# A change to a kernel

A Trainium2 kernel in raw Bass for eight cores. Each change is traced through the code before it is run; then its result is given, and at the end why.

## The inputs

From the reference program:

~~~python
kernel_name = 'mk_adj_preln_d2_adj_r2_b9fc50'
~~~

The reference program's inputs, by name, type and shape, before any split over the cores:

~~~text
x: float32 [8, 1024, 128]
adj: float32 [8, 1024, 1024]
L0_gnn_fc_w: float32 [128, 1024]
L0_gnn_fc_b: float32 [1024]
L0_gnn_q_w: float32 [128, 1]
L0_gnn_q_b: float32 [1]
L0_gnn_k_w: float32 [128, 1]
L0_gnn_k_b: float32 [1]
L0_gnn_fp_w: float32 [1024, 128]
L0_gnn_fp_b: float32 [128]
L1_gnn_w_se: float32 [3, 128]
L1_gnn_b_se: float32 [3]
L1_gnn_conv1_w: float32 [128, 128, 1]
L1_gnn_bn1_g: float32 [128]
L1_gnn_bn1_b: float32 [128]
L1_gnn_bn1_m: float32 [128]
L1_gnn_bn1_v: float32 [128]
L1_gnn_conv2_w: float32 [128, 128, 17]
L1_gnn_bn2_g: float32 [128]
L1_gnn_bn2_b: float32 [128]
L1_gnn_bn2_m: float32 [128]
L1_gnn_bn2_v: float32 [128]
L1_gnn_w_msg: float32 [128, 128]
L1_gnn_b_msg: float32 [128]
L1_gnn_w_ih: float32 [384, 256]
L1_gnn_b_ih: float32 [384]
L1_gnn_w_hh: float32 [384, 128]
L1_gnn_b_hh: float32 [384]
~~~

## The kernel

This version passes the check below. Parts that the changes do not touch are left out, as marked.

~~~python
import math
from contextlib import ExitStack
import numpy as np
import concourse.bass as bass
from concourse import mybir
F32 = mybir.dt.float32
F32R = mybir.dt.float32r
ALU = mybir.AluOpType
ACT = mybir.ActivationFunctionType
AX = mybir.AxisListType
CORES = 8
P = 128
N, D, H, S = 1024, 128, 8, 3
T = N // P
HALF = N // 2
QUARTER = N // 4
W = D + 1
TAPS = 17
PAD = TAPS // 2
EPS = 1e-5
SLOPE = 0.01
HALF_C = math.exp(30.0)
HALF_SPAN = (1.0 - SLOPE) / 2
WARM_UP = (18, 4)
RING = 16
R_ROWS = 2
PARTS = ((0, 5), (5, T))
FIRST_PARTS = ((0, T // 2), (T // 2, T))
JOBS = [(0, *part) for part in FIRST_PARTS] + [(h, 0, T) for h in range(1, H - 2)] + [(h, *part) for part in PARTS for h in (H - 2, H - 1)]
JOB_OF_HEAD = [[job[0] for job in JOBS].index(h) for h in range(H)]
JOBS_DONE = (len(JOBS) - 2, len(JOBS))
ROWS_PROD, ROWS_SQ_N, ROWS_SQ_M = (0, 4), (32, 2), (64, 2)
FEATURES = 96
SIDE_ROWS = 4 * S + 4
Q_HI, Q_LO = 4 * S + 2, 4 * S + 3
SIDE = 32
MSG_COLS = D + S
MSG_GROUPS = (((0, 3, 0), (3, 5, 1)), ((5, 8, 2),))
VEC = {}
# ... lines 40 to 44 left out
VEC_COLS = _at
VEC_FIRST = VEC["fp_b"][0]
KQ = 2 * H
KQ_WIDE = P // 2
LATE = {"w_msg": (0, D), "conv1": (D, 2 * D), "w_dist": (2 * D, 2 * D + FEATURES),
        "w_hh": (2 * D + FEATURES, 2 * D + FEATURES + 3 * D)}
LATE_COLS = 2 * D + FEATURES + 3 * D
RAW_COLS = TAPS * D + 6 * D
def build(nc, x, adj_t_in, fc_t_in, fp_in, vecs_in, late_in, raw_in, out, r_dram):
    with ExitStack() as ctx:
        def sb(name, shape, dt=F32):
            return ctx.enter_context(nc.sbuf_tensor(name, shape, dt))
        def sem(name):
            return ctx.enter_context(nc.semaphore(name))
        with nc.sbuf_tensor("ring", [P, RING, N], F32) as ring, nc.sbuf_tensor("adj_t", [P, T, N], F32) as adj_t, \
                nc.sbuf_tensor("x_in", [P, T, D], F32) as x_in, nc.sbuf_tensor("h0", [P, T, D], F32) as h0:
# ... lines 61 to 69 left out
        with nc.sbuf_tensor("values0", [P, T, W], F32) as values0, nc.sbuf_tensor("values1", [P, T, W], F32) as values1:
# ... lines 71 to 73 left out
        with nc.sbuf_tensor("values2", [P, T, W], F32) as values2, nc.sbuf_tensor("values3", [P, T, W], F32) as values3:
            pass
        dist_l, dist_r = sb("dist_l", [P, T * W], F32R)[:, 0:N], sb("dist_r", [P, T * W], F32R)[:, 0:N]
        values += [values2, values3]
        with nc.sbuf_tensor("r_row0", [P, N], F32) as r_row0:
            pass
        feat = sb("feat", [P, 4 * SIDE, T], F32R)
# ... lines 81 to 109 left out
        with nc.sbuf_tensor("fc_t", [P, H, D], F32) as fc_t, nc.sbuf_tensor("fp", [P, H, D], F32) as fp:
# ... lines 111 to 151 left out
        def vec(name):
            return vecs[:, VEC[name][0]:VEC[name][1]]
        ident, bn = vec("ident"), vec("bn").rearrange("p (l v) -> p l v", l=2)
        b_gate_in = vec("b_gate").rearrange("p (s g) -> p s g", s=2)
        b_dist, dist_scale, minus_lo = vec("b_dist"), vec("dist_scale"), vec("minus_lo")
        w_msg, conv1_w, w_dist, w_hh = (late[:, a:b] for a, b in (LATE["w_msg"], LATE["conv1"], LATE["w_dist"],
                                                                 LATE["w_hh"]))
        banks = ctx.enter_context(nc.psum_tensor("banks", [P, 8, HALF], F32))
        def bank_pair(i):
            return banks[:, i:i + 2, :].rearrange("p c n -> p (c n)")
        o_ps = [banks[:, 0:3, :], banks[:, 3:6, :]]
        slot_b = bank_pair(6)
        q0_ps = bank_pair(1)
        w_kq_ps, bias_ps = banks[:, 5, :].rearrange("p (h c) -> p h c", h=H), banks[:, 4, 0:H]
        w_first_ps = banks[:, 0, 0:2 * D]
        kt_ps, km_ps = banks[0:H, 0, 2 * P:3 * P], banks[:, 0, 3 * P:3 * P + H]
        kqv_ps = banks[:, 3:6, 0:3 * (KQ + D)].rearrange("p b (k c) -> p b k c", k=3)
        rt_ps = banks[0:H * T, 5, 3 * P:4 * P]
        w_rest_ps, bout_ps = slot_b[:, 0:(H - 2) * D], slot_b[:, (H - 2) * D:(H - 1) * D]
        b_coord_ps = slot_b[:, (H - 1) * D:(H - 1) * D + S]
        h1_turn_ps = [banks[:, 6:8, :].rearrange("p c n -> p (c n)")[:, 0:5 * P], banks[:, 0, 0:3 * P]]
        conv1_ps, turned_ps = bank_pair(4), bank_pair(1)
        msg_banks = [banks[:, b, 0:3 * MSG_COLS].rearrange("p (k c) -> p k c", k=3) for b in (6, 7, 1)]
        conv2_ps = [banks[:, 3, :], banks[:, 0, :]]
        dist_ps = [bank_pair(1), bank_pair(4)]
        x1_turn_ps, nmp_ps = bank_pair(6), bank_pair(6)
        gate_h_ps, gate_r_ps = bank_pair(1), bank_pair(4)
        gate_n_ps = [banks[:, 0, :], banks[:, 3, :]]
        gate_z_pieces = [(slice(0, HALF), banks[:, 6, :]), (slice(HALF, HALF + QUARTER), banks[:, 7, 0:QUARTER]),
                         (slice(HALF + QUARTER, N), banks[:, 1, 0:QUARTER])]
        def first_values(t):
            return kqv_ps[:, t // 3, t % 3, KQ:]
        def o_block(j, i):
            return o_ps[j % 2][:, i // 3, (i % 3) * W:(i % 3 + 1) * W]
        x_loaded = [sem(f"x_loaded{i}") for i in range(2)]
# ... lines 187 to 197 left out
        bn_step, bias_ready = sem("bn_step"), sem("bias_ready")
# ... lines 199 to 215 left out
        rden_ready, head_added, y_ready = sem("rden_ready"), sem("head_added"), sem("y_ready")
        x_half_ready, y_tanh_ready, x1_ready = sem("x_half_ready"), sem("y_tanh_ready"), sem("x1_ready")
        h1_turned, h1_t_ready = sem("h1_turned"), sem("h1_t_ready")
        h1_biased_ready = sem("h1_biased_ready")
        x1_turned, x1_t_ready = sem("x1_turned"), sem("x1_t_ready")
        w_msg_dist_ready, b_diag_ready, b_coord_product = sem("w_msg_dist_ready"), sem("b_diag_ready"), sem("b_coord_product")
        b_msg_dist_ready, feat_clear = sem("b_msg_dist_ready"), sem("feat_clear")
        feat_lo_ready = sem("feat_lo_ready")
        squares_ready, sq_ready, feat_hi_ready, feat_ready = sem("squares_ready"), sem("sq_ready"), sem("feat_hi_ready"), sem("feat_ready")
        feat_turned, dist_ready = sem("feat_turned"), sem("dist_ready")
        conv1_product, conv_raw_ready = sem("conv1_product"), sem("conv_raw_ready")
        conv_filled, conv_hi_ready, conv_lo_ready = sem("conv_filled"), sem("conv_hi_ready"), sem("conv_lo_ready")
        msg_product, msg_added, msg_ready = sem("msg_product"), sem("msg_added"), sem("msg_ready")
# ... lines 229 to 242 left out
        out_stored = [sem(f"out_stored{i}") for i in range(3)]
        def block(buf, t):
            return buf[:, t * P:(t + 1) * P]
        def half(buf, i):
            return buf[:, i * HALF:(i + 1) * HALF]
        def tile_slot(j, t):
            return (T * j + t) % RING
        def token_columns(part):
            return slice(PARTS[part][0] * P, PARTS[part][1] * P)
        def pieces(part):
            a, b = PARTS[part][0] * P, PARTS[part][1] * P
            cuts = [a] + [c for c in (HALF,) if a < c < b] + [b]
            return [slice(c, d) for c, d in zip(cuts, cuts[1:])]
        LN_PARTS = (((0, 4), (4, T)), PARTS)
        LATE_TAPS = 4
        def values_done(h, t):
            if h < 2:
                return T * h + t + 1
            return T * 2 * (h // 2) + T * (t // (T // 2)) + 2 * (t % (T // 2)) + h % 2 + 1
        blk = ctx.enter_context(nc.Block())
        def load_x(eng, part):
            span = slice(*LN_PARTS[0][part])
            eng.dma_start(x_in[:, span, :], x[:, span, :]).then_inc(x_loaded[part], 16)
        @blk.sync
        def _(sp):
            load_x(sp, 0)
            sp.dma_start(vecs[:, 0:VEC_FIRST], vecs_in[:, 0:VEC_FIRST]).then_inc(vecs_loaded[0], 16)
# ... lines 270 to 283 left out
            for i, (cols, _) in enumerate(gate_z_pieces):
                sp.wait_ge(out_ready, i + 1)
                sp.dma_start(out[:, cols], out_t[:, cols]).then_inc(out_stored[i], 16)
            for i in range(len(gate_z_pieces)):
                sp.wait_ge(out_stored[i], 16)
        @blk.gpsimd
        def _(pool):
            pool.memset(ones[:, :], 1.0).then_inc(consts_ready, 1)
            pool.memset(minus_half[:, :], -0.5).then_inc(consts_ready, 1)
            def rstd(layer, part):
                s, span = ln[layer], slice(*LN_PARTS[layer][part])
                pool.wait_ge(s["s_mv"], part + 1)
                pool.tensor_scalar(s["var"][:, span], s["mv"][:, span, 1], EPS, None, ALU.add).then_inc(s["s_var"], 1)
                pool.wait_ge(s["s_var"], part + 1)
                pool.tensor_tensor(s["rstd"][:, span], s["var"][:, span], minus_half[:, span], ALU.pow)\
                    .then_inc(s["s_rstd"], 1)
# ... lines 300 to 309 left out
            pool.tensor_copy(w_msg_dist[:, 0:D], w_msg)
            pool.tensor_copy(w_msg_dist[:, D:MSG_COLS], w_dist[:, 0:S]).then_inc(w_msg_dist_ready, 1)
            rstd(1, 0)
            pool.wait_ge(tile_filled, T * JOBS_DONE[0])
            pool.wait_ge(tile_filled, T * len(JOBS))
            pool.tensor_scalar(feat[:, :, :], ones[:, 0:T][:, None, :].to_broadcast([P, 4 * SIDE, T]), 0.0, None, ALU.mult)\
# ... lines 316 to 320 left out
            rstd(1, 1)
            pool.wait_ge(h1_t_ready, 2)
            pool.tensor_copy(h1_hi[:, 0:N], h1_t[:, :]).then_inc(h1_hi_ready, 1)
            pool.wait_ge(h1_hi_ready, 1)
            pool.tensor_tensor(h1_lo[:, 0:N], h1_t[:, :], h1_hi[:, 0:N].bitcast(F32), ALU.subtract).then_inc(h1_split, 1)
        @blk.tensor
        def _(pe):
# ... lines 328 to 332 left out
            def turn_h0(part):
                pe.wait_ge(ln[0]["s_out"], part + 1)
                pe.wait_ge(h0_act_ready, part + 1)
                for t in range(*LN_PARTS[0][part]):
                    last = pe.transpose(block(slot_b, t), h0[:, t, :], ident)
                last.then_inc(h0_turned, 1)
            def score_bias():
                pe.wait_ge(kq_sum_rep_ready, 1)
                pe.matmul(bias_ps, kq_sum_rep[:, :], vec("fcb"), start=True, stop=True).then_inc(bias_product, 1)
            def first_value_weights():
                pe.wait_ge(fp_loaded, 16)
                for h in range(2):
                    last = pe.matmul(block(w_first_ps, h), fc_t[:, h, :], fp[:, h, :], start=True, stop=True)
                last.then_inc(w_product, 1)
            def other_value_weights():
                pe.wait_ge(values_ready, 2 * T)
                for h in range(2, H):
                    last = pe.matmul(block(w_rest_ps, h - 2), fc_t[:, h, :], fp[:, h, :], start=True, stop=True)
                last.then_inc(w_product, 1)
            def scores_and_values(t):
                last = pe.matmul(kqv_ps[:, t // 3, t % 3, :], block(h0_t, t), w_all[:, 0:KQ + D], start=True, stop=True)
                if t in (5, T - 1):
                    last.then_inc(k_scored, 1)
            def head_values(h):
                for t in range(T):
                    last = pe.matmul(block(slot_b, t), block(h0_t, t), w_val[:, h, :], start=True, stop=True)
                    if t % (T // 2) == T // 2 - 1:
                        last.then_inc(z_ready, 1)
            def pair_values(k):
                pe.wait_ge(values_ready, T * (k + 2))
                pe.wait_ge(h0_split, 1)
                pe.wait_ge(w_val_split, 1)
                cols = slice(k // 2 * 2 * D, (k // 2 + 1) * 2 * D)
                for i in range(T // 2):
                    t = k % 2 * (T // 2) + i
                    slot = slot_b[:, i * 2 * D:(i + 1) * 2 * D]
                    pe.matmul(slot, block(h0_hi, t), w_val_hi[:, cols], start=True, stop=False)
                    pe.matmul(slot, block(h0_hi, t), w_val_lo[:, cols], start=False, stop=False)
                    last = pe.matmul(slot, block(h0_lo, t), w_val_hi[:, cols], start=False, stop=True)
                last.then_inc(z_ready, 1)
            def spread_q0(i):
                cols = slice(i * N // 4, (i + 1) * N // 4)
                pe.matmul(q0_ps[:, cols], wq_rep[:, :], h0_t[:, cols], start=True, stop=True).then_inc(q0_product, 1)
            pe.wait_ge(vecs_loaded[0], 16)
            pe.wait_ge(fc_loaded, 16)
# ... lines 378 to 393 left out
            pe.wait_ge(k_part_ready, 1)
            pe.transpose(kt_ps, k_part[:, :], ident).then_inc(k_part_turned, 1)
            spread_q0(1)
            pe.wait_ge(k_diag_ready, 1)
# ... lines 398 to 401 left out
            def turn_query_rows():
                pe.wait_ge(r_col_ready, 1)
                pe.wait_ge(values_ready, T)
                pe.matmul(rt_ps, r_col[:, :, :].rearrange("p h t -> p (h t)"), ident, start=True, stop=True)\
                  .then_inc(r_turned, 1)
            def output_bias():
                pe.wait_ge(fp_acc_ready, H)
                pe.wait_ge(vecs_loaded[1], 16)
                pe.wait_ge(values_ready, T * 5)
                pe.matmul(bout_ps, ones[:, :], fp_acc[:, :], start=True, stop=False)
                pe.matmul(bout_ps, ident, vec("fp_b"), start=False, stop=True)
                pe.wait_ge(b_diag_ready, 1)
                pe.matmul(b_coord_ps, ones[0:S, :], b_dist_diag[:, :], start=True, stop=True).then_inc(bout_product, 1)
            def turn_h1(part):
                pe.wait_ge(ln[1]["s_out"], part + 1)
                if part == 0:
                    pe.wait_ge(values_ready, T * H)
                a, b = PARTS[part]
                for t in range(a, b):
                    last = pe.transpose(block(h1_turn_ps[part], t - a), h1[:, t, :], ident)
                last.then_inc(h1_turned, 1)
            def attend(j, side):
                h, first, end = JOBS[j]
                if j >= 2:
                    pe.wait_ge(head_added, j - 1)
                for t in range(T):
                    pe.wait_ge(values_ready, values_done(h, T - 1 if j == 1 else t))
                    pe.wait_ge(tile_filled, T * j + t + 1)
                    for work in side.get(t, ()):
                        work()
                    scores = ring[:, tile_slot(j, t), :]
                    for i in range(end - first):
                        last = pe.matmul(o_block(j, i), block(scores, first + i), values[h % 4][:, t, :],
                                         start=(t == 0 and i % 3 == 0), stop=(t == T - 1), skip_group_check=True)
                    last.then_inc(tile_used, 1)
            for j in range(len(JOBS)):
                h = JOBS[j][0]
                if h == 0:
                    attend(j, {4: [turn_query_rows]} if j == 0 else {1: [other_value_weights]})
                    continue
                if h == 1:
                    pe.wait_ge(r_turned_read, 1)
                if h == 4:
                    pe.wait_ge(b_out_ready, 1)
                if j == JOB_OF_HEAD[h] and h < H - 1:
                    pair_values(h - 1)
                attend(j, {5: [output_bias]} if h == 3 else {T - 2: [lambda: turn_h1(0)]} if j == len(JOBS) - 1 else {})
            def project(ps, w, part, rows, done):
                for cols in pieces(part):
                    last = pe.matmul(ps[0:rows, cols], w, h1_t[:, cols], start=True, stop=True)
                last.then_inc(done, 1)
            def messages(part):
                for a, b, g in MSG_GROUPS[part]:
                    for t in range(a, b):
                        last = pe.matmul(msg_banks[g][:, t - a, :], block(h1_t, t), w_msg_dist[:, :], start=True, stop=True)
                    last.then_inc(msg_product, 1)
            def project_part(part):
                pe.wait_ge(h1_t_ready, part + 1)
                if part == 0:
                    pe.wait_ge(head_added, JOBS_DONE[0])
                    pe.wait_ge(w_msg_dist_ready, 1)
                    project(conv1_ps, conv1_w, part, P, conv1_product)
                    messages(part)
                else:
                    pe.wait_ge(b_msg_dist_ready, 2)
                    messages(part)
                    pe.wait_ge(conv_hi_ready, 1)
                    project(conv1_ps, conv1_w, part, P, conv1_product)
            def turn_features():
                pe.wait_ge(feat_clear, 2)
                pe.wait_ge(feat_ready, 2)
                pe.wait_ge(msg_added, 3)
                for t in range(T):
                    last = pe.transpose(block(turned_ps, t), feat.bitcast(F32)[:, :, t], ident)
                last.then_inc(feat_turned, 1)
            def convolve(i, side):
                for k in range(TAPS):
                    for work in side.get(k, ()):
                        work()
                    at = slice(i * HALF + k, i * HALF + k + HALF)
                    for n, (w, v) in enumerate(((conv2_hi, conv_hi), (conv2_lo, conv_hi), (conv2_hi, conv_lo))):
                        if n == 2 and i == 0 and k < LATE_TAPS:
                            continue
                        last = pe.matmul(conv2_ps[i], w[:, k, :], v[:, at], start=(k == 0 and n == 0),
                                         stop=(k == TAPS - 1 and n == 2))
                    if i == 0 and k == LATE_TAPS - 1:
                        pe.wait_ge(conv_lo_ready, 1)
                        for k_late in range(LATE_TAPS):
                            pe.matmul(conv2_ps[i], conv2_hi[:, k_late, :], conv_lo[:, k_late:k_late + HALF],
                                      start=False, stop=False, skip_group_check=True)
                last.then_inc(conv2_product, 1)
            def turn_x1():
                pe.wait_ge(msg_added, 3)
                for t in range(T):
                    last = pe.transpose(block(x1_turn_ps, t), x1[:, t, :], ident)
                last.then_inc(x1_turned, 1)
            def distances(m):
                if m == 0:
                    pe.wait_ge(dist_ready, 2)
                elif m == 1:
                    pe.wait_ge(conv_hi_ready, 2)
                else:
                    pe.wait_ge(kern_ready, m - 1)
                for i in range(2):
                    rows = slice(i * SIDE, i * SIDE + SIDE_ROWS)
                    last = pe.matmul(half(dist_ps[m % 2], i), block(dist_l, m)[rows, :], half(dist_r, i)[rows, :],
                                     start=True, stop=True)
                last.then_inc(dist_product, 1)
            def pass_messages(m):
                if m == 0:
                    pe.wait_ge(msg_split, 1)
                    pe.wait_ge(x1_t_ready, 1)
                pe.wait_ge(kern_split, m + 1)
                terms = ((msg_hi, kern_hi), (msg_lo, kern_hi), (msg_hi, kern_lo))
                for i in range(2):
                    for n, (sent, tiles) in enumerate(terms):
                        last = pe.matmul(half(nmp_ps, i), sent[:, m, :], half(tiles[m], i), start=(m == 0 and n == 0),
                                         stop=(m == T - 1 and n == len(terms) - 1), skip_group_check=True)
                if m == T - 1:
                    last.then_inc(nmp_product, 1)
            def from_in(g, i):
                hi, lo = ((x_conv_hi, x_conv_lo), (nmp_hi, nmp_lo))[i]
                w_hi, w_lo = w_ih_hi[:, i, g * D:(g + 1) * D], w_ih_lo[:, i, g * D:(g + 1) * D]
                return [(w_hi, hi), (w_hi, lo), (w_lo, hi)]
            def gate(slots, early, late_terms, done, by_halves=False):
                for first, group in ((True, early), (False, late_terms)):
                    if not first and group:
                        pe.wait_ge(nmp_ready, 2)
                    for i in range(2):
                        for n, (w, v) in enumerate(group):
                            ends = n == len(group) - 1 and (not first or not late_terms)
                            last = pe.matmul(slots[i], w, half(v, i), start=(first and n == 0), stop=ends,
                                             skip_group_check=True)
                        if group is (late_terms or early) and (by_halves or i == 1):
                            last.then_inc(done, 1)
            def hidden(g):
                w_hi, w_lo = w_hh_hi[:, g * D:(g + 1) * D], w_hh_lo[:, g * D:(g + 1) * D]
                return [(w_hi, h1_hi), (w_hi, h1_lo), (w_lo, h1_hi)]
            def halves(slot):
                return [half(slot, 0), half(slot, 1)]
            pe.wait_ge(late_loaded, 16)
            project_part(0)
            pe.wait_ge(conv_filled, 1)
            pe.wait_ge(split_ready, 2)
            pe.wait_ge(pads_ready, 1)
            pe.wait_ge(head_added, JOBS_DONE[1])
            convolve(0, {5: [lambda: turn_h1(1)], 8: [lambda: project_part(1)], 13: [turn_features]})
            turn_x1()
            pe.wait_ge(conv_lo_ready, 2)
            convolve(1, {2 * m + 2: [lambda m=m: distances(m)] for m in range(T)})
            for m in range(T):
                pass_messages(m)
            pe.wait_ge(kern_ready, T)
            pe.wait_ge(w_hh_split, 1)
            pe.wait_ge(h1_split, 1)
            gate(halves(gate_h_ps), hidden(2), [], gate_h_product)
            pe.wait_ge(x_conv_ready, 2)
            gate(halves(gate_r_ps), hidden(0) + from_in(0, 0), from_in(0, 1), gate_r_product, by_halves=True)
            gate(gate_n_ps, from_in(2, 0), from_in(2, 1), gate_n_product, by_halves=True)
            for i, (cols, slot) in enumerate(gate_z_pieces):
                if i == 2:
                    pe.wait_ge(gh_ready, 1)
                terms = hidden(1) + from_in(1, 0) + from_in(1, 1)
                for n, (w, v) in enumerate(terms):
                    last = pe.matmul(slot, w, v[:, cols], start=(n == 0), stop=(n == len(terms) - 1))
                last.then_inc(gate_z_product, 1)
        @blk.scalar
        def _(act):
            def copy(dst, src):
                return act.activation(dst, src, ACT.Copy)
            load_x(act, 1)
            for part, (a, b) in enumerate(LN_PARTS[0]):
                act.wait_ge(ln_shift_ready, part + 1)
                for t in range((a + b) // 2, b):
# ... lines 576 to 578 left out
            act.wait_ge(kq_product, 1)
            copy(w_kq.rearrange("p (i h) -> p h i", i=2), w_kq_ps[:, :, 0:2]).then_inc(w_kq_ready, 1)
            act.wait_ge(h0_turned, 1)
            act.activation(half(h0_t, 0), half(slot_b, 0), ACT.Relu).then_inc(h0_t_ready[0], 1)
            act.wait_ge(w_product, 1)
            copy(w_val[:, 0:2, :].rearrange("p h d -> p (h d)"), w_first_ps).then_inc(w_val_ready, 1)
            act.wait_ge(q0_ready, 1)
            act.activation(half(r_row[0], 0), half(r_row[0], 0), ACT.Exp, scale=-HALF_SPAN).then_inc(r0_half_ready, 1)
# ... lines 587 to 592 left out
            def scale_values(h):
                for t in range(T):
                    if h > 0 and t % (T // 2) == 0:
                        act.wait_ge(z_ready, 2 * (h - 1) + t // (T // 2) + 1)
                    if t == 0:
                        copy(values[h][:, :, D:W], v_col[:, :, h:h + 1])
                    act.activation(values[h][:, t, 0:D], first_values(t) if h == 0 else block(slot_b, t), ACT.Copy,
                                   scale=v_col[:, t, h:h + 1]).then_inc(values_ready, 1)
            def scale_pair(k):
                act.wait_ge(z_ready, 2 + k + 1)
                heads = (k // 2 * 2 + 2, k // 2 * 2 + 3)
                if k % 2 == 0:
                    for h in heads:
                        copy(values[h % 4][:, :, D:W], v_col[:, :, h:h + 1])
                for i in range(T // 2):
                    t = k % 2 * (T // 2) + i
                    for h in heads:
                        act.activation(values[h % 4][:, t, 0:D], slot_b[:, (2 * i + h % 2) * D:(2 * i + h % 2 + 1) * D],
                                       ACT.Copy, scale=v_col[:, t, h:h + 1]).then_inc(values_ready, 1)
            def query_rows():
                act.wait_ge(q_ready, 1)
                act.activation(r_col[:, :, :], r_col[:, :, :], ACT.Exp, scale=-HALF_SPAN).then_inc(r_half_ready, 1)
                act.wait_ge(r_half_ready, 1)
                act.activation(r_col[:, :, :], r_col[:, :, :], ACT.Square, scale=HALF_C).then_inc(r_col_ready, 1)
            def store_query_rows():
                act.wait_ge(r_turned, 1)
                copy(r_turned_sb[:, :], rt_ps).then_inc(r_turned_read, 1)
                act.wait_ge(r_turned_read, 1)
                act.dma_start(r_dram.rearrange("h (t n) -> (h t) n", t=T), r_turned_sb[:, :]).then_inc(r_stored, 16)
# ... lines 622 to 626 left out
            scale_values(1)
            copy(h0_hi, h0_t[:, :]).then_inc(h0_hi_ready, 1)
            for k in range(-1, H - 2):
                if k >= 0:
                    scale_pair(k)
                else:
# ... lines 633 to 635 left out
                    act.wait_ge(w_product, 2)
                    copy(w_val_hi, w_rest_ps).then_inc(w_val_hi_ready, 1)
                if k == 2:
                    act.wait_ge(bout_product, 1)
                    copy(b_msg_dist[:, D:MSG_COLS], b_coord_ps).then_inc(b_msg_dist_ready, 1)
                    copy(b_out[:, :], bout_ps).then_inc(b_out_ready, 1)
                    act.wait_ge(raw_loaded, 16)
                    copy(conv2_hi[:, :, :].rearrange("p k o -> p (k o)"), taps_raw).then_inc(split_hi_ready, 1)
                elif k == 3:
                    copy(w_ih_hi[:, :, :].rearrange("p i n -> p (i n)"), ih_raw).then_inc(split_hi_ready, 1)
                    act.wait_ge(late_loaded, 16)
                    copy(w_hh_hi[:, :], w_hh).then_inc(w_hh_hi_ready, 1)
            def tanh_y(part):
                act.wait_ge(head_added, JOBS_DONE[part])
                span = slice(*PARTS[part])
                act.activation(y_tanh[:, span, :], y[:, span, :], ACT.Tanh, scale=0.5).then_inc(y_tanh_ready, 1)
            def copy_h1_t(part):
                act.wait_ge(h1_turned, part + 1)
                act.activation(h1_t[:, token_columns(part)], h1_turn_ps[part], ACT.Relu).then_inc(h1_t_ready, 1)
            def conv_input(part):
                cols = token_columns(part)
                act.wait_ge(conv1_product, part + 1)
                act.activation(conv_hi[:, PAD + cols.start:PAD + cols.stop], conv1_ps[:, cols], ACT.Relu,
                               bias=bn_aff[:, 0, 1:2], scale=bn_aff[:, 0, 0:1]).then_inc(conv_filled, 1)
                act.activation(conv_raw[:, cols], conv1_ps[:, cols], ACT.Relu, bias=bn_aff[:, 0, 1:2],
                               scale=bn_aff[:, 0, 0:1]).then_inc(conv_hi_ready, 1)
            def copy_features(side, buf):
                act.wait_ge(feat_turned, 1)
                copy(buf[0:2 * SIDE, :], turned_ps[side * 2 * SIDE:(side + 1) * 2 * SIDE, :]).then_inc(dist_ready, 1)
            tanh_y(0)
            copy_h1_t(0)
            tanh_y(1)
            act.wait_ge(bias_ready, 2)
            conv_input(0)
            copy_h1_t(1)
            conv_input(1)
            copy_features(0, dist_l)
            copy_features(1, dist_r)
            act.wait_ge(h1_t_ready, 2)
            act.activation(h1_biased[:, :], h1_t[:, :], ACT.Identity, bias=bn_aff[:, 1, 1:2]).then_inc(h1_biased_ready, 1)
            act.wait_ge(msg_ready, 1)
            copy(msg_hi[:, :, :], msg).then_inc(msg_hi_ready, 1)
            def split_kernel_hi(m):
                act.wait_ge(masked_ready, m + 1)
                copy(kern_hi[m], kern[m]).then_inc(kern_hi_ready, 1)
            def conv_hi_part(i):
                act.wait_ge(conv2_added, i + 1)
                act.activation(half(x_conv_hi, i), half(x_conv, i), ACT.Relu).then_inc(x_conv_hi_ready, 1)
            act.wait_ge(x1_turned, 1)
            copy(x1_t[:, :], x1_turn_ps).then_inc(x1_t_ready, 1)
            for m in range(T):
                act.wait_ge(dist_product, m + 1)
# ... lines 688 to 695 left out
            for i in range(2):
                copy(half(nmp_hi, i), half(nmp_ps, i)).then_inc(nmp_hi_ready, 1)
            act.wait_ge(gate_h_product, 1)
            act.activation(gh_half[:, :], gate_h_ps, ACT.Identity, bias=b_gate[:, 2:3], scale=0.5).then_inc(gh_ready, 1)
# ... lines 700 to 707 left out
            for i, (cols, slot) in enumerate(gate_z_pieces):
                act.wait_ge(gate_z_product, i + 1)
                act.activation(z_gate[:, cols], slot, ACT.Tanh, bias=b_gate[:, 1:2], scale=0.5).then_inc(z_tanh_ready, 1)
        @blk.vector
        def _(dve):
            def moments(layer, src, part):
                s, (a, b) = ln[layer], LN_PARTS[layer][part]
                for t in range(a, b):
                    last = dve.bn_stats(s["stats"][:, t, :], src[:, t, :])
                last.then_inc(s["s_stats"], 1)
                dve.wait_ge(s["s_stats"], part + 1)
                for t in range(a, b):
                    last = dve.bn_aggr(s["mv"][:, t, :], s["stats"][:, t, :])
                last.then_inc(s["s_mv"], 1)
            def normalise(layer, src, dst, part):
                s, (a, b) = ln[layer], LN_PARTS[layer][part]
                dve.wait_ge(s["s_rstd"], part + 1)
                if layer == 0:
                    b = (a + b) // 2
                    dve.scalar_tensor_tensor(out=ln_shift[:, b:b + 2], in0=s["mv"][:, b:b + 2, 0], scalar=-1.0,
                                             in1=s["rstd"][:, b:b + 2], op0=ALU.mult, op1=ALU.mult)\
                       .then_inc(ln_shift_ready, 1)
                for t in range(a, b):
                    last = dve.tensor_scalar(dst[:, t, :], src[:, t, :], s["mv"][:, t, 0:1], s["rstd"][:, t:t + 1],
                                             ALU.subtract, ALU.mult)
                last.then_inc(s["s_out"], 1)
# ... lines 734 to 759 left out
            dve.wait_ge(k_max_ready, 1)
            dve.tensor_scalar(k_diag[:, :], ident[0:H, 0:H], k_max[:, 0:1], None, ALU.mult).then_inc(k_diag_ready, 1)
            dve.wait_ge(k_max_spread, 1)
            dve.wait_ge(b_sum_ready, 1)
# ... lines 764 to 767 left out
            def shift_q0(i):
                dve.wait_ge(q0_product, 2 * (i + 1))
                dve.tensor_scalar(half(r_row[0], i), half(q0_ps, i), q_shift[:, 0:1], 0.0, ALU.add, ALU.max)\
                   .then_inc(q0_ready, 1)
            def square_q0(i):
                dve.wait_ge(r0_half_ready, i + 1)
                dve.scalar_tensor_tensor(out=half(r_row[0], i), in0=half(r_row[0], i), scalar=HALF_C ** 2,
                                         in1=half(r_row[0], i), op0=ALU.mult, op1=ALU.mult).then_inc(r0_ready, 1)
            shift_q0(0)
            square_q0(0)
            def query_columns():
                dve.tensor_tensor(r_col[:, :, :].rearrange("p h t -> p t h"), kq_sb[:, :, H:KQ],
                                  q_shift[:, None, :].to_broadcast([P, T, H]), ALU.add).then_inc(q_shifted, 1)
                dve.wait_ge(q_shifted, 1)
                dve.tensor_scalar(r_col[:, :, :], r_col[:, :, :], 0.0, None, ALU.max).then_inc(q_ready, 1)
            def sum_output_bias():
                for h in range(H):
                    if h == 0:
                        dve.tensor_scalar(fp_acc[:, :], fp[:, 0, :], vec("fcb")[:, 0:1], None, ALU.mult)\
                           .then_inc(fp_acc_ready, 1)
                        continue
                    dve.wait_ge(fp_acc_ready, h)
                    dve.scalar_tensor_tensor(out=fp_acc[:, :], in0=fp[:, h, :], scalar=vec("fcb")[:, h:h + 1],
                                             in1=fp_acc[:, :], op0=ALU.mult, op1=ALU.add).then_inc(fp_acc_ready, 1)
            def add_output_bias():
                dve.wait_ge(b_out_ready, 1)
                dve.wait_ge(head_added, JOB_OF_HEAD[5])
                dve.tensor_tensor(y[:, :, :], y[:, :, :], b_out[:, None, :].to_broadcast([P, T, D]), ALU.add)\
                   .then_inc(y_ready, 1)
# ... lines 797 to 817 left out
            def add_head(j):
# ... lines 819 to 823 left out
                else:
                    dve.wait_ge(head_added, j)
                if j == JOB_OF_HEAD[5]:
                    dve.wait_ge(y_ready, 2)
# ... lines 828 to 833 left out
                for i in range(blocks):
                    last = dve.scalar_tensor_tensor(out=y[:, first + i, :], in0=o_block(j, i)[:, 0:D],
                                                    scalar=rden[:, i:i + 1], in1=y[:, first + i, :], op0=ALU.mult,
                                                    op1=ALU.add)
                last.then_inc(head_added, 1)
            def late_biases():
                for buf in (conv_hi, conv_lo):
# ... lines 841 to 847 left out
                dve.wait_ge(bn_step, 4)
                dve.tensor_tensor(bn_aff[:, :, 1], bn[:, :, 1], bn_tmp[:, :, 0], ALU.subtract).then_inc(bias_ready, 1)
                dve.tensor_tensor(b_gate[:, 0:2], b_gate_in[:, 0, 0:2], b_gate_in[:, 1, 0:2], ALU.add)
                dve.tensor_copy(b_gate[:, 2:3], b_gate_in[:, 1, 2:3]).then_inc(bn_step, 1)
                dve.wait_ge(bn_step, 5)
                dve.tensor_scalar(b_gate[:, :], b_gate[:, :], 0.5, None, ALU.mult).then_inc(bias_ready, 1)
                dve.tensor_scalar(b_dist_diag[:, :], ident[0:S, 0:S], b_dist[0:S, 1:2], None, ALU.mult).then_inc(b_diag_ready, 1)
                dve.wait_ge(vecs_loaded[1], 16)
                dve.tensor_copy(b_msg_dist[:, 0:D], vec("b_msg")).then_inc(b_msg_dist_ready, 1)
            def split_lo(n, lo, whole, hi):
                dve.wait_ge(split_hi_ready, n + 1)
                dve.tensor_tensor(lo, whole, hi.bitcast(F32), ALU.subtract).then_inc(split_ready, 1)
            def first_output(part):
                span = slice(*PARTS[part])
                dve.wait_ge(y_tanh_ready, part + 1)
                dve.scalar_tensor_tensor(out=x1[:, span, :], in0=y_tanh[:, span, :], scalar=0.5,
                                         in1=x_in[:, span, :], op0=ALU.mult, op1=ALU.add).then_inc(x1_ready, 1)
                dve.wait_ge(x1_ready, part + 1)
                moments(1, x1, part)
            def split_conv_in(part):
                cols = token_columns(part)
                padded = slice(PAD + cols.start, PAD + cols.stop)
                dve.wait_ge(conv_hi_ready, part + 1)
                dve.tensor_tensor(conv_lo[:, padded], conv_raw[:, cols], conv_hi[:, padded].bitcast(F32),
                                  ALU.subtract).then_inc(conv_lo_ready, 1)
            def messages(part):
                dve.wait_ge(b_msg_dist_ready, 2)
                for a, b, g in MSG_GROUPS[part]:
                    dve.wait_ge(msg_product, g + 1)
                    dve.tensor_tensor(msg_dist[:, a:b, :], msg_banks[g][:, 0:b - a, :],
                                      b_msg_dist[:, None, :].to_broadcast([P, b - a, MSG_COLS]), ALU.add).then_inc(msg_added, 1)
            def features(part):
                a, b = PARTS[part]
                n = b - a
                s = coords[:, :, a:b]
                twice = s[:, None, :, :].to_broadcast([P, 2, S, n])
                dve.wait_ge(msg_added, 2 + part)
                dve.tensor_tensor(squares[:, :, a:b], s, s, ALU.mult).then_inc(squares_ready, 1)
                dve.wait_ge(feat_clear, 2)
                split = [(feat_l[:, 0:4 * S, a:b].rearrange("p (k e c) t -> p k e c t", k=2, e=2)[:, :, 0],
                          feat_l[:, 0:4 * S, a:b].rearrange("p (k e c) t -> p k e c t", k=2, e=2)[:, :, 1]),
                         (feat_r[:, 0:4 * S, a:b].rearrange("p (e k c) t -> p k e c t", k=2, e=2)[:, :, 0],
                          feat_r[:, 0:4 * S, a:b].rearrange("p (e k c) t -> p k e c t", k=2, e=2)[:, :, 1])]
                for high, _ in split:
                    dve.tensor_copy(high, twice).then_inc(feat_hi_ready, 1)
                dve.wait_ge(squares_ready, part + 1)
                dve.tensor_reduce(sq[:, a:b], squares[:, :, a:b].rearrange("p c t -> p t c"), AX.X, ALU.add)\
                   .then_inc(sq_ready, 1)
                dve.wait_ge(feat_hi_ready, 3 * part + 2)
                for high, low in split:
                    dve.tensor_tensor(low, twice, high.bitcast(F32), ALU.subtract)
                dve.wait_ge(sq_ready, part + 1)
                sums = sq[:, None, a:b].to_broadcast([P, 2, n])
                q_hi = feat[:, Q_HI:2 * SIDE + Q_HI - 1:2 * SIDE - 2, a:b]
                q_lo = feat[:, Q_LO:2 * SIDE + Q_LO - 1:2 * SIDE - 2, a:b]
                dve.tensor_copy(q_hi, sums).then_inc(feat_hi_ready, 1)
                dve.wait_ge(feat_hi_ready, 3 * part + 3)
                dve.tensor_tensor(q_lo, sums, q_hi.bitcast(F32), ALU.subtract).then_inc(feat_lo_ready, 1)
                dve.wait_ge(feat_lo_ready, part + 1)
                dve.tensor_copy(feat_copies[:, :, 1, :, a:b], feat_copies[:, :, 0, :, a:b]).then_inc(feat_ready, 1)
            def rectify_messages():
                dve.wait_ge(msg_added, 3)
                dve.tensor_scalar(msg, msg, 0.0, None, ALU.max).then_inc(msg_ready, 1)
            def mask_kernel(m):
                dve.wait_ge(kern_ready, m + 1)
                dve.tensor_tensor(kern[m], kern[m], adj_t[:, m, :], ALU.mult).then_inc(masked_ready, 1)
            def split_messages():
                dve.wait_ge(msg_hi_ready, 1)
                dve.wait_ge(x1_ready, 2)
                dve.tensor_tensor(msg_lo[:, :, :], msg, msg_hi[:, :, :].bitcast(F32), ALU.subtract).then_inc(msg_split, 1)
            def split_kernel_lo(m):
                dve.wait_ge(kern_hi_ready, m + 1)
                dve.tensor_tensor(kern_lo[m], kern[m], kern_hi[m].bitcast(F32), ALU.subtract).then_inc(kern_split, 1)
            def conv_add(i):
                dve.wait_ge(conv2_product, i + 1)
                dve.wait_ge(h1_biased_ready, 1)
                dve.scalar_tensor_tensor(out=half(x_conv, i), in0=conv2_ps[i], scalar=bn_aff[:, 1, 0:1],
                                         in1=half(h1_biased, i), op0=ALU.mult, op1=ALU.add).then_inc(conv2_added, 1)
            def conv_lo_part(i):
                dve.wait_ge(x_conv_hi_ready, i + 1)
                dve.scalar_tensor_tensor(out=half(x_conv_lo, i), in0=half(x_conv, i), scalar=0.0,
                                         in1=half(x_conv_hi, i).bitcast(F32), op0=ALU.max,
                                         op1=ALU.subtract).then_inc(x_conv_ready, 1)
# ... lines 931 to 940 left out
            for j in range(len(JOBS)):
# ... lines 942 to 959 left out
                    add_output_bias()
                    split_lo(1, w_ih_lo[:, :, :].rearrange("p i n -> p (i n)"), ih_raw,
                             w_ih_hi[:, :, :].rearrange("p i n -> p (i n)"))
                elif j == JOB_OF_HEAD[5]:
                    dve.wait_ge(w_hh_hi_ready, 1)
                    dve.tensor_tensor(w_hh_lo[:, :], w_hh, w_hh_hi[:, :].bitcast(F32), ALU.subtract).then_inc(w_hh_split, 1)
                elif j == JOBS_DONE[0] - 1:
                    dve.wait_ge(x_half_ready, 1)
                    first_output(0)
                    normalise(1, x1, h1, 0)
            first_output(1)
            split_conv_in(0)
            normalise(1, x1, h1, 1)
            messages(0)
            features(0)
            messages(1)
            features(1)
            split_conv_in(1)
            rectify_messages()
            conv_add(0)
            mask_kernel(0)
            split_messages()
            mask_kernel(1)
            split_kernel_lo(0)
            conv_lo_part(0)
            for m in range(2, T):
# ... lines 986 to 1009 left out
            for i, (cols, _) in enumerate(gate_z_pieces):
                dve.wait_ge(z_tanh_ready, i + 1)
                dve.wait_ge(step_ready, 1 if i == 0 else 2)
                dve.scalar_tensor_tensor(out=out_t[:, cols], in0=z_gate[:, cols], scalar=1.0, in1=step[:, cols],
                                         op0=ALU.subtract, op1=ALU.mult).then_inc(step_scaled, 1)
# ... lines 1015 to 1017 left out
def _side_by_side(columns, widths):
    joined = np.zeros((P, sum(widths)), np.float32)
    at = 0
    for a, width in zip(columns, widths):
        joined[:a.shape[0], at:at + width] = a
        at += width
    return joined
def kernel(**inputs):
# ... lines 1026 to 1028 left out
    def l0(name):
        return a["L0_gnn_" + name]
    def l1(name):
        return a["L1_gnn_" + name]
    def rows(v):
        return np.broadcast_to(v.reshape(1, -1), (P, v.size))
    def by_gate(v):
        return v.reshape(3, P).T
    b_dist = np.zeros((FEATURES, 2), np.float32)
    for side, groups in enumerate(((ROWS_PROD, ROWS_SQ_M), (ROWS_PROD, ROWS_SQ_N))):
# ... lines 1039 to 1047 left out
    for side, groups in enumerate((((S, 3 * S), (64 + S, 64 + 2 * S)), ((2 * S, 4 * S), (32 + S, 32 + 2 * S)))):
# ... lines 1049 to 1055 left out
        ident=np.eye(P, dtype=np.float32), k_rep=np.broadcast_to(l0("k_w"), (P, P)),
# ... lines 1057 to 1077 left out
    args = [nc.dram_tensor(name, v.shape, F32, kind="ExternalInput").ap() for name, v in in_maps[0].items()]
    out = nc.dram_tensor("out_t", (D, N), F32, kind="ExternalOutput").ap()
    r_dram = nc.dram_tensor("r_rows", (H, N), F32, kind="Internal").ap()
# ... lines 1081 to 1084 left out
~~~

## The check

Each version is built for the chip and then run in the instruction-level simulator with its race detector on. The run must end, and the outputs must be finite and agree with the reference within bounds. A version can fail by a data race, a semaphore race, a deadlock, NaN or inf, wrong values, a read of memory that it has not written, or a refusal by the build. The simulator fills memory that was never written with NaN and refuses most reads of bytes that still belong to an earlier tile.

## Change 1, to the kernel above

~~~diff
--- before.py
+++ after.py
@@ -170,8 +170,8 @@
         w_rest_ps, bout_ps = slot_b[:, 0:(H - 2) * D], slot_b[:, (H - 2) * D:(H - 1) * D]
         b_coord_ps = slot_b[:, (H - 1) * D:(H - 1) * D + S]
         h1_turn_ps = [banks[:, 6:8, :].rearrange("p c n -> p (c n)")[:, 0:5 * P], banks[:, 0, 0:3 * P]]
-        conv1_ps, turned_ps = bank_pair(4), bank_pair(1)
-        msg_banks = [banks[:, b, 0:3 * MSG_COLS].rearrange("p (k c) -> p k c", k=3) for b in (6, 7, 1)]
+        conv1_ps, turned_ps = bank_pair(4), [bank_pair(1), banks[:, 6, :]]
+        msg_banks = [banks[:, b, 0:3 * MSG_COLS].rearrange("p (k c) -> p k c", k=3) for b in (6, 7, 0)]
         conv2_ps = [banks[:, 3, :], banks[:, 0, :]]
         dist_ps = [bank_pair(1), bank_pair(4)]
         x1_turn_ps, nmp_ps = bank_pair(6), bank_pair(6)
@@ -254,7 +254,8 @@
             cuts = [a] + [c for c in (HALF,) if a < c < b] + [b]
             return [slice(c, d) for c, d in zip(cuts, cuts[1:])]
         LN_PARTS = (((0, 4), (4, T)), PARTS)
-        LATE_TAPS = 4
+        LATE_TAPS = 8
+        DIST_TAPS = (0, 2, 5, 7, 10, 12, 15)
         def values_done(h, t):
             if h < 2:
                 return T * h + t + 1
@@ -451,28 +452,21 @@
                     last = pe.matmul(ps[0:rows, cols], w, h1_t[:, cols], start=True, stop=True)
                 last.then_inc(done, 1)
             def messages(part):
+                pe.wait_ge(h1_t_ready, part + 1)
                 for a, b, g in MSG_GROUPS[part]:
                     for t in range(a, b):
                         last = pe.matmul(msg_banks[g][:, t - a, :], block(h1_t, t), w_msg_dist[:, :], start=True, stop=True)
                     last.then_inc(msg_product, 1)
-            def project_part(part):
-                pe.wait_ge(h1_t_ready, part + 1)
-                if part == 0:
-                    pe.wait_ge(head_added, JOBS_DONE[0])
-                    pe.wait_ge(w_msg_dist_ready, 1)
-                    project(conv1_ps, conv1_w, part, P, conv1_product)
-                    messages(part)
-                else:
-                    pe.wait_ge(b_msg_dist_ready, 2)
-                    messages(part)
+            def first_conv(part):
+                if part == 1:
                     pe.wait_ge(conv_hi_ready, 1)
-                    project(conv1_ps, conv1_w, part, P, conv1_product)
-            def turn_features():
+                project(conv1_ps, conv1_w, part, P, conv1_product)
+            def turn_features(part):
                 pe.wait_ge(feat_clear, 2)
-                pe.wait_ge(feat_ready, 2)
-                pe.wait_ge(msg_added, 3)
-                for t in range(T):
-                    last = pe.transpose(block(turned_ps, t), feat.bitcast(F32)[:, :, t], ident)
+                pe.wait_ge(feat_ready, part + 1)
+                a, b = PARTS[part]
+                for t in range(a, b):
+                    last = pe.transpose(block(turned_ps[part], t - a), feat.bitcast(F32)[:, :, t], ident)
                 last.then_inc(feat_turned, 1)
             def convolve(i, side):
                 for k in range(TAPS):
@@ -491,13 +485,13 @@
                                       start=False, stop=False, skip_group_check=True)
                 last.then_inc(conv2_product, 1)
             def turn_x1():
-                pe.wait_ge(msg_added, 3)
+                pe.wait_ge(dist_ready, 4)
                 for t in range(T):
                     last = pe.transpose(block(x1_turn_ps, t), x1[:, t, :], ident)
                 last.then_inc(x1_turned, 1)
             def distances(m):
                 if m == 0:
-                    pe.wait_ge(dist_ready, 2)
+                    pe.wait_ge(dist_ready, 4)
                 elif m == 1:
                     pe.wait_ge(conv_hi_ready, 2)
                 else:
@@ -540,17 +534,24 @@
             def halves(slot):
                 return [half(slot, 0), half(slot, 1)]
             pe.wait_ge(late_loaded, 16)
-            project_part(0)
+            pe.wait_ge(w_msg_dist_ready, 1)
+            pe.wait_ge(h1_t_ready, 1)
+            pe.wait_ge(head_added, JOBS_DONE[0])
+            first_conv(0)
+            messages(0)
             pe.wait_ge(conv_filled, 1)
             pe.wait_ge(split_ready, 2)
             pe.wait_ge(pads_ready, 1)
             pe.wait_ge(head_added, JOBS_DONE[1])
-            convolve(0, {5: [lambda: turn_h1(1)], 8: [lambda: project_part(1)], 13: [turn_features]})
+            convolve(0, {8: [lambda: turn_h1(1)], 10: [lambda: messages(1)], 11: [lambda: turn_features(0), lambda: first_conv(1)],
+                         14: [lambda: turn_features(1)]})
             turn_x1()
             pe.wait_ge(conv_lo_ready, 2)
-            convolve(1, {2 * m + 2: [lambda m=m: distances(m)] for m in range(T)})
+            convolve(1, {k: [lambda m=m: distances(m)] for m, k in enumerate(DIST_TAPS)})
             for m in range(T):
                 pass_messages(m)
+                if m == 0:
+                    distances(T - 1)
             pe.wait_ge(kern_ready, T)
             pe.wait_ge(w_hh_split, 1)
             pe.wait_ge(h1_split, 1)
@@ -652,25 +653,31 @@
             def copy_h1_t(part):
                 act.wait_ge(h1_turned, part + 1)
                 act.activation(h1_t[:, token_columns(part)], h1_turn_ps[part], ACT.Relu).then_inc(h1_t_ready, 1)
-            def conv_input(part):
+            def conv_input_hi(part):
                 cols = token_columns(part)
                 act.wait_ge(conv1_product, part + 1)
                 act.activation(conv_hi[:, PAD + cols.start:PAD + cols.stop], conv1_ps[:, cols], ACT.Relu,
                                bias=bn_aff[:, 0, 1:2], scale=bn_aff[:, 0, 0:1]).then_inc(conv_filled, 1)
+            def conv_input_raw(part):
+                cols = token_columns(part)
                 act.activation(conv_raw[:, cols], conv1_ps[:, cols], ACT.Relu, bias=bn_aff[:, 0, 1:2],
                                scale=bn_aff[:, 0, 0:1]).then_inc(conv_hi_ready, 1)
-            def copy_features(side, buf):
-                act.wait_ge(feat_turned, 1)
-                copy(buf[0:2 * SIDE, :], turned_ps[side * 2 * SIDE:(side + 1) * 2 * SIDE, :]).then_inc(dist_ready, 1)
+            def copy_features(part):
+                cols = token_columns(part)
+                act.wait_ge(feat_turned, part + 1)
+                for side, buf in enumerate((dist_l, dist_r)):
+                    copy(buf[0:2 * SIDE, cols], turned_ps[part][side * 2 * SIDE:(side + 1) * 2 * SIDE, 0:cols.stop - cols.start]).then_inc(dist_ready, 1)
             tanh_y(0)
             copy_h1_t(0)
+            act.wait_ge(bias_ready, 2)
+            conv_input_hi(0)
             tanh_y(1)
-            act.wait_ge(bias_ready, 2)
-            conv_input(0)
+            conv_input_raw(0)
             copy_h1_t(1)
-            conv_input(1)
-            copy_features(0, dist_l)
-            copy_features(1, dist_r)
+            copy_features(0)
+            conv_input_hi(1)
+            conv_input_raw(1)
+            copy_features(1)
             act.wait_ge(h1_t_ready, 2)
             act.activation(h1_biased[:, :], h1_t[:, :], ACT.Identity, bias=bn_aff[:, 1, 1:2]).then_inc(h1_biased_ready, 1)
             act.wait_ge(msg_ready, 1)
@@ -969,8 +976,8 @@
                     normalise(1, x1, h1, 0)
             first_output(1)
             split_conv_in(0)
+            messages(0)
             normalise(1, x1, h1, 1)
-            messages(0)
             features(0)
             messages(1)
             features(1)
~~~

### Trace

**Step 1. Diff in order.**
- `turned_ps` becomes [banks 1-2, bank 6]. Message group 2 moves from bank 1 to bank 0.
- `LATE_TAPS` 4 to 8. New `DIST_TAPS`, seven entries.
- PE: `messages` gains `h1_t_ready`. `project_part` splits into `first_conv` and `messages`, and the wait `b_msg_dist_ready` 2 goes. `turn_features` goes by part and loses its `msg_added` wait.
- `turn_x1` and `distances(0)` wait `dist_ready` 4.
- PE order: side work at taps 8, 10, 11, 14. `distances(7)` moves behind `pass_messages(0)`.
- ACT: `conv_input` is split, its hi half ahead of `tanh_y(1)`. `copy_features` goes by part.
- DVE: `messages(0)` moves ahead of `normalise(1, x1, h1, 1)`.

**Step 2. Constants.** T=8. JOBS holds 2+5+4=11 entries, so JOBS_DONE=(9, 11). Part 0 is tokens 0:640, part 1 is 640:1024. Jobs 8 and 10 use banks 0-2, job 9 uses bank 3 (three blocks).

**Step 3. Bank 0.** Users in turn: job 10's output, `h1_turn_ps[1]`, group 2, `conv2_ps[1]`. `turn_h1(1)` comes after PE's `head_added` 11, so DVE has left job 10. Does group 2 overwrite columns that ACT still reads? `messages(1)` opens with `h1_t_ready` 2, the increment on that ACT read. DVE reads group 2 after `msg_product` 3. `convolve(1)` starts bank 0 without a direct `msg_added` wait. However, `turn_features(1)` waits `feat_ready` 2, and `features(1)` waits `msg_added` 2+1=3 before incrementing it. The chain holds.

**Step 4. Banks 1, 2 and 6, 7.** `turned_ps[0]` takes five blocks: four in bank 1, one in bank 2. Their last reader was `add_head(10)`, covered by `head_added` 11. `distances(0)` reuses them after `dist_ready` 4, which follows both ACT reads of part 0. `turned_ps[1]` takes 384 columns of bank 6, where group 0 sat. `feat_ready` 2 lies after `msg_added` 3, so DVE is out of banks 6 and 7. `turn_x1` writes 6-7 after `dist_ready` 4, so ACT is out of bank 6. The increments number two per part, four in all, matching the constant.

**Step 5. Banks 4 and 5.** `first_conv(0)` writes 0:512 in bank 4 and 512:640 in bank 5 after `head_added` 9. Job 9 used bank 3 only. `first_conv(1)` writes 640:1024 in bank 5, which ACT read for part 0. `conv_hi_ready` 1 sits on the raw read, which follows the hi read in ACT's FIFO queue, and the hi read's own completion was needed for `conv_filled` 1, which PE also waits for. `distances(1)` keeps `conv_hi_ready` 2.

**Step 6. Late taps.** At i=0, k=0..7 issue two products each. After k=7 PE waits `conv_lo_ready` 1 and adds taps 0..7 from `conv_lo`; k=8..16 issue all three. So all 17 taps get the third term. The start is at k=0, n=0 and the stop at k=16, n=2. The widest read is 16+512=528, and part 0 fills columns 8:648, so part 1's writes are disjoint. Pads are covered by `pads_ready`.

**Step 7. Could the new order lock up?** ACT: `conv_input_hi(0)` needs `conv1_product` 1, which needs `h1_t_ready` 1, already given by ACT, and `head_added` 9. `tanh_y(1)` needs `head_added` 11, which needs job 10's matmuls, issued before `first_conv(0)`. `bias_ready` 2 comes from `late_biases`. Its body is partly omitted, but it also gives `b_diag_ready`, which PE needs at head 3, so it runs inside the job loop and not behind `first_output(1)`.

DVE then runs `first_output(1)`, `split_conv_in(0)` (raw 0), `messages(0)` (`msg_product` 2, before the convolution on PE), and `normalise`. PE passes tap 7 with `conv_lo_ready` 1, then tap 8 with `s_out` 2. ACT's `copy_h1_t(1)` opens tap 10. Tap 11 needs `feat_ready` 1, and `features(0)` needs only `msg_added` 2. ACT takes `feat_turned` 1, then `conv1_product` 2, then `feat_turned` 2; PE issues in exactly that order. DVE's `messages(1)` needs tap 10 only. There is no cycle here.

**Step 8. `distances(7)`.** `enumerate(DIST_TAPS)` covers m=0..6, and the call after `pass_messages(0)` supplies m=7. It waits `kern_ready` 6, so kernel 5 has left banks 4-5. `pass_messages(0)` accumulates in 6-7. Before m=7 PE now needs `kern_split` 1. On DVE `split_kernel_lo(0)` stands after `mask_kernel(1)`, ahead of the loop over m=2..7, so DVE asks for only two kernels. Where ACT calls `split_kernel_hi(0)` is left out; if it stood behind the eighth kernel this would lock, but nothing printed suggests it. `distances(6)` at tap 15 waits `kern_ready` 5, looser than the former tap 16.

**Step 9. Feature columns.** PE reads `feat[:, :, 0..4]` while DVE writes `feat[..., 5:8]`. Is anything shared? T is innermost, so bytes interleave with stride 8 but do not coincide: `features(1)` writes only `a:b` slices, `feat_copies` included. Clearing is covered by `feat_clear` 2. No element is shared.

**Step 10. Moved SBUF writes.** `conv_hi` part 0 is now written before `tanh_y(1)` reads `y`. Its allocation is left out. Any PE reader of ring or values is finished, since `conv1_product` is in PE order after job 10, and MATMULs complete in order, as the Trainium skill's TensorE page states. `y` itself would matter only if the two shared bytes, and no printed line shows that. `dist_l` and `dist_r` take the place of values2 and values3; heads 6 and 7 were read before `feat_turned` 1. Moving `messages(0)` on DVE drops no wait for its operands: `b_msg_dist_ready` 2 and `msg_product` remain there, which also answers the PE wait that was removed.

**Step 11. `x1` for `turn_x1`.** DVE waited `x1_ready` 2 inside `first_output(1)` before the later `feat_ready` 2 that PE waits for, so the replaced wait still covers it.

**Step 12. Legality.** The ACT copies start at partitions 0 and 64 of PSUM, write partition 0 of SBUF, with shapes 64x640 and 64x384 on both sides. Each transpose stays in one bank. The old names `project_part` and `conv_input` have no printed caller left.

**Step 13. Weighing.** Nothing printed fails. The riskiest new access is group 2 in bank 0 between `h1_turn_ps[1]` and `conv2_ps[1]`; it is closed by `pe.wait_ge(h1_t_ready, part + 1)` and by `feat_ready` resting on `msg_added` 3. Residual doubt lies in the omitted ACT loop and allocations. The forecast is a pass.

Verdict before the run: it passes the check (chance of passing: 80 in 100).

### Result

The version passed the check. It also gave the right result on a Trainium2 chip.

## Why change 1 passed

A near version failed with a data race:

~~~text
PsumBankConflict: PSUM bank conflict (core 0): PE WRITE(banks) and the earlier Activation READ(banks) both use PSUM bank 2, partitions 0-31, and nothing orders them: the earlier instruction is Activation instruction #104 and engine PE is only synchronized with Activation instructions through #103.
Prior Instruction I-1465 : ACT Activation wait:S[feat_turned]>=1 out=[dt.float32r@dist_l_set:[[1032, 64], [1, 640]]] in=[dt.float32@banks_set+512:[[4096, 64], [1, 640]], 0, 1, 0] func=ActivationFunctionType.Copy  update:S[dist_ready]++1
[cut]
~~~

From that version to this one:

~~~diff
--- before.py
+++ after.py
@@ -171,5 +171,5 @@
         b_coord_ps = slot_b[:, (H - 1) * D:(H - 1) * D + S]
         h1_turn_ps = [banks[:, 6:8, :].rearrange("p c n -> p (c n)")[:, 0:5 * P], banks[:, 0, 0:3 * P]]
-        conv1_ps, turned_ps = bank_pair(4), bank_pair(1)
+        conv1_ps, turned_ps = bank_pair(4), [bank_pair(1), banks[:, 6, :]]
         msg_banks = [banks[:, b, 0:3 * MSG_COLS].rearrange("p (k c) -> p k c", k=3) for b in (6, 7, 0)]
         conv2_ps = [banks[:, 3, :], banks[:, 0, :]]
@@ -465,6 +465,7 @@
                 pe.wait_ge(feat_clear, 2)
                 pe.wait_ge(feat_ready, part + 1)
-                for t in range(*PARTS[part]):
-                    last = pe.transpose(block(turned_ps, t), feat.bitcast(F32)[:, :, t], ident)
+                a, b = PARTS[part]
+                for t in range(a, b):
+                    last = pe.transpose(block(turned_ps[part], t - a), feat.bitcast(F32)[:, :, t], ident)
                 last.then_inc(feat_turned, 1)
             def convolve(i, side):
@@ -485,5 +486,5 @@
                 last.then_inc(conv2_product, 1)
             def turn_x1():
-                pe.wait_ge(msg_added, 3)
+                pe.wait_ge(dist_ready, 4)
                 for t in range(T):
                     last = pe.transpose(block(x1_turn_ps, t), x1[:, t, :], ident)
@@ -666,5 +667,5 @@
                 act.wait_ge(feat_turned, part + 1)
                 for side, buf in enumerate((dist_l, dist_r)):
-                    copy(buf[0:2 * SIDE, cols], turned_ps[side * 2 * SIDE:(side + 1) * 2 * SIDE, cols]).then_inc(dist_ready, 1)
+                    copy(buf[0:2 * SIDE, cols], turned_ps[part][side * 2 * SIDE:(side + 1) * 2 * SIDE, 0:cols.stop - cols.start]).then_inc(dist_ready, 1)
             tanh_y(0)
             copy_h1_t(0)
~~~

Splitting the feature turn by part could most easily have broken where PE turns part 1 while ACT still copies part 0. `turn_features(1)` waits only for `feat_clear` and `feat_ready`, neither of which rests on `copy_features(0)`. PE's earlier waits on ACT, `h1_t_ready` 2 and `conv_hi_ready` 1, rest on ACT work before that copy, so nothing orders it behind `copy_features(0)`. Safety comes from placement: `[bank_pair(1), banks[:, 6, :]]` puts part 0's five blocks in banks 1-2 and part 1's three in bank 6.

The near version kept one `bank_pair(1)`. Part 0 took columns 0:640, whose last 128 lie in bank 2; part 1 took 640:1024, also bank 2. The message names the ACT read into `dist_l`, 640 columns from offset 512, and a PE write to bank 2. The printed part does not name the PE instruction. After part 0's transposes, part 1's are the only printed PE writes to bank 2 that do not follow `dist_ready` 4, for which `distances(0)` waits. PE is synchronized through #103, likely `copy_h1_t(1)`, and the read is #104. The columns are disjoint, but the PSUM page's rule is per bank and quadrant, which the message applies.

Bank 6 then needs its own guards. `feat_ready` 2 follows `msg_added` 3, so DVE has left group 0, and `pe.wait_ge(dist_ready, 4)` holds `turn_x1` behind ACT's copies from bank 6.

The trace in hindsight. Step 4 decided it: it places the parts in banks 1-2 and 6 and closes the reuse with `dist_ready` 4. It never asks directly whether part 1's transposes meet ACT's part 0 copy. Step 2 is false at "Jobs 8 and 10 use banks 0-2": job 8 has five blocks, banks 0-1, and job 10 has three, bank 0. Step 4 is therefore false at "Their last reader was `add_head(10)`": bank 1 was last job 8's, bank 2 job 6's. `head_added` 11 covers both. Step 7 says too little at "`features(0)` needs only `msg_added` 2": it also waits for `feat_clear` 2. Steps 7, 8 and 10 leaned on left-out calls and allocations (`late_biases`, ACT's kernel loop, `conv_hi` against `y`); the pass settles these for the check.

To carry over. When one PSUM turn is split into parts that another engine copies out separately, check by bank, not column, whether a later part's write can meet the earlier part's read, and recheck the waits of the next user of any newly chosen bank.
